# A change to a kernel

A Trainium2 kernel in raw Bass. Each change is traced through the code before it is run; then its result is given, and at the end why.

## The inputs

From the reference program:

~~~python
kernel_name = 'mk_recurrent_d2_jaxref_r8_1ca995'
~~~

The reference program's inputs, by name, type and shape:

~~~text
L0_attn_x: float32 [16, 256, 128]
L0_attn_W: float32 [128, 128]
L0_attn_b: float32 [128]
L0_ffn_shared_gate: float32 [256, 128]
L0_ffn_shared_up: float32 [256, 128]
L0_ffn_shared_down: float32 [128, 256]
L0_ffn_gate_w: float32 [8, 128, 256]
L0_ffn_up_w: float32 [8, 128, 256]
L0_ffn_down_w: float32 [8, 256, 128]
L0_ffn_router_w: float32 [8, 128]
L0_ffn_routing_bias: float32 [8]
L1_attn_Wqkv: float32 [128, 128]
L1_attn_temp: float32 [16, 1]
L1_attn_Wout: float32 [128, 128]
L1_attn_bout: float32 [128]
L1_ffn_Wp1: float32 [128, 128]
L1_ffn_bp1: float32 [128]
L1_ffn_Wp2: float32 [128, 8]
L1_ffn_bp2: float32 [8]
L1_ffn_W1: float32 [8, 128, 256]
L1_ffn_b1: float32 [8, 256]
L1_ffn_W2: float32 [8, 256, 128]
L1_ffn_b2: float32 [8, 128]
L1_ffn_Wo: float32 [128, 128]
L1_ffn_bo: float32 [128]
~~~

## The kernel

This version passes the check below.

~~~python
from contextlib import ExitStack
import numpy as np
import concourse.bass as bass
from concourse import mybir
F32 = mybir.dt.float32
BF16 = mybir.dt.bfloat16
I32 = mybir.dt.int32
U32 = mybir.dt.uint32
ALU = mybir.AluOpType
ACT = mybir.ActivationFunctionType
AX = mybir.AxisListType.X
NB = 16
NT = 32
NE = 8
NU = 71
NG = 18
ROW = 130
NOWHERE = 1 << 20
EPS = 1e-5
CW, _c = {}, 0
for _n, _w in [("ident", 128), ("dist", 512), ("upper", 128), ("e8", 256), ("unit", 72), ("head", 16)]:
    CW[_n] = (_c, _c + _w)
    _c += _w
CK = _c
AW, _c = {}, 0
for _n, _w in [("w0", 128), ("router", 8), ("rbias", 8), ("b0", 1)]:
    AW[_n] = (_c, _c + _w)
    _c += _w
AK = _c
DW, _c = {}, 0
for _n, _w in [("qkv", 128), ("wout", 128), ("wp1", 128), ("wp2", 8), ("bp1", 1), ("bp2", 8), ("temp", 16),
               ("bout", 128), ("wo", 128), ("bo", 128)]:
    DW[_n] = (_c, _c + _w)
    _c += _w
DK = _c
EK = 516
class Line:
    def __init__(self, sem):
        self.sem, self.count, self.steps, self.past = sem, 0, [], {}
    def wait(self, *toks):
        for t in toks:
            if t is None:
                continue
            if isinstance(t, list):
                self.wait(*t)
                continue
            sem, v = t
            if self.past.get(sem.name, 0) < v:
                self.past[sem.name] = v
                self.steps.append(lambda e, s=sem, n=v: e.wait_ge(s, n))
    def do(self, fn, *toks):
        self.wait(*toks)
        self.steps.append(fn)
    def tell(self, fn, *toks):
        self.wait(*toks)
        self.count += 1
        self.steps.append(lambda e, f=fn: f(e).then_inc(self.sem, 1))
        return (self.sem, self.count)
    def dma(self, fn, box, *toks):
        self.wait(*toks)
        box[1] += 16
        self.steps.append(lambda e, f=fn, s=box[0]: f(e).then_inc(s, 16))
        return (box[0], box[1])
    def run(self, e):
        for s in self.steps:
            s(e)
def mm(out, lhsT, rhs, start=True, stop=True):
    return lambda e: e.matmul(out, lhsT, rhs, start=start, stop=stop)
def tr(out, in_, ident):
    return lambda e: e.transpose(out, in_, ident)
def act(out, in_, func, bias=0.0, scale=1.0, accum=None):
    if accum is None:
        return lambda e: e.activation(out, in_, func, bias=bias, scale=scale)
    return lambda e: e.activation(out, in_, func, bias=bias, scale=scale, accum_out=accum)
def cp(out, in_):
    return lambda e: e.tensor_copy(out, in_)
def tt(out, a, b, op):
    return lambda e: e.tensor_tensor(out, a, b, op)
def ts(out, a, s1, s2=None, op0=ALU.mult, op1=None):
    if op1 is None:
        return lambda e: e.tensor_scalar(out, a, s1, None, op0)
    return lambda e: e.tensor_scalar(out, a, s1, s2, op0, op1)
def stt(out, a, s, b, op0, op1):
    return lambda e: e.scalar_tensor_tensor(out=out, in0=a, scalar=s, in1=b, op0=op0, op1=op1)
def ttr(out, a, b, op0, op1, init, accum):
    return lambda e: e.tensor_tensor_reduce(out, a, b, 1.0, init, op0, op1, accum)
def red(out, a, op, negate=False):
    if negate:
        return lambda e: e.tensor_reduce(out, a, AX, op, negate=True)
    return lambda e: e.tensor_reduce(out, a, AX, op)
def rcp(out, a):
    return lambda e: e.reciprocal(out, a)
def scan(out, a, b):
    return lambda e: e.tensor_tensor_scan(out, a, b, 0.0, ALU.mult, ALU.add)
def bc(ap, shape):
    return ap.unsqueeze(len(shape) - 1).broadcast_to(shape)
def program(nc, D, out):
    with ExitStack() as ctx:
        def sb(name, shape, dt=F32):
            return ctx.enter_context(nc.sbuf_tensor(name, shape, dt))
        def sem(name):
            return ctx.enter_context(nc.semaphore(name))
        X = sb("X", [128, NT, 128])
        XA = sb("XA", [128, NT, ROW])
        XB = sb("XB", [128, NT, ROW])
        XT = sb("XT", [128, NT * 128])
        FT = sb("FT", [128, NT * 128])
        F = sb("F", [128, NT, 128])
        S = sb("S", [128, NT, 128])
        SH = sb("SH", [128, NT, 128])
        C = sb("C", [128, CK])
        WA = sb("WA", [128, AK])
        WB = sb("WB", [128, 768])
        WE = sb("WE", [128, NE * 768])
        WD = sb("WD", [128, DK])
        DI = sb("DI", [128, 64], I32)
        E = sb("E", [128, 2, 2, 256])
        PR = sb("PR", [128, 2, 2, 256])
        PT = sb("PT", [128, 2, 2, 256])
        ST = sb("ST", [128, NT, 6])
        MV = sb("MV", [128, NT, 2])
        RS = sb("RS", [128, NT])
        NM = sb("NM", [128, NT])
        SU = sb("SU", [128, NT])
        EPSB = sb("EPSB", [128, 1])
        BFC = sb("BFC", [128, 3, 256], BF16)
        RW = sb("RW", [128, 12, 32])
        POS = sb("POS", [128, 2, NT], I32)
        NI = sb("NI", [128, 2, 8], I32)
        EU = sb("EU", [128, 72])
        EUI = sb("EUI", [128, 72], I32)
        ONE = sb("ONE", [128, 256])
        ZB = sb("ZB", [128, ROW])
        XS = sb("XS", [128, 4, 4, ROW])
        XG = sb("XG", [128, 2, 512])
        HT = sb("HT", [128, 3, 256])
        YS = sb("YS", [128, 8, 128])
        SG = FT[:, 0:1536].rearrange("p (a b) -> p a b", a=3)
        HH = FT[:, 1536:3072].rearrange("p (a b) -> p a b", a=3)
        XB_flat = XB[:, :, :].rearrange("p t r -> p (t r)")
        xs_flat = XS[:, :, :, :].rearrange("p a b c -> p (a b c)")
        xg_flat = XG[:, :, :].rearrange("p a b -> p (a b)")
        R8 = xs_flat[:, 0:2048].rearrange("p (a b) -> p a b", a=8)
        WS = xs_flat[:, 0:4 * EK].rearrange("p (a b) -> p a b", a=4)
        UC = xg_flat[:, 0:504].rearrange("p (u e) -> p u e", e=7)
        JK = xg_flat.rearrange("p (a b) -> p a b", a=4)
        PXP = YS[:, :, :].rearrange("p (a b) d -> p a b d", a=2)
        WE2 = WE[:, 0:4096]
        YC = [T.rearrange("p (b q d) -> p b q d", b=8, q=4) for T in (XB_flat[:, 0:4096], WE2)]
        OT = WE[:, 4096:5120].rearrange("p (a b) -> p a b", a=2)
        LG = WE[:, 5120:5632].rearrange("p (t h) -> p t h", h=16)
        HB = WE[:, 5632:5888].rearrange("p (b h) -> p b h", h=16)
        MX = WE[:, 5888:5952].rearrange("p (s t) -> p s t", s=2)
        SM = sb("SM", [128, 8, 32])
        A1 = sb("A1", [128, 16])
        SEL = sb("SEL", [8, 2, 5, 8])
        SELI = sb("SELI", [8, 2, 8], U32)
        BO3 = sb("BO3", [128, 128])
        PS = [ctx.enter_context(nc.psum_tensor(f"PS{i}", [128, 512], F32)) for i in range(8)]
        xs = nc.dram_tensor("xs_scratch", [NG * 4 * 128, ROW], F32, kind="Internal").ap()
        yc = nc.dram_tensor("yc_scratch", [NB * 128 * 4, 128], F32, kind="Internal").ap()
        def c_(n):
            return C[:, CW[n][0]:CW[n][1]]
        def a_(n):
            return WA[:, AW[n][0]:AW[n][1]]
        def d_(n):
            return WD[:, DW[n][0]:DW[n][1]]
        ident = c_("ident")
        pe, dve, sc, po, sp = (Line(sem(n)) for n in ("pe", "dve", "act", "pool", "sp"))
        box = {}
        def dsem(name):
            if name not in box:
                box[name] = [sem("d_" + name), 0]
            return box[name]
        def load(dst, src, name, *toks):
            return sp.dma(lambda e: e.dma_start(dst, src), dsem(name), *toks)
        def tile(T, t, n=1):
            return T[:, t * 128:(t + n) * 128]
        free = [None] * 8
        x_in = []
        def load_x(c):
            for b in (2 * c, 2 * c + 1):
                tok = load(X[:, 2 * b:2 * b + 2, :].rearrange("p i d -> p (i d)"),
                           D["x"][b].rearrange("(p i) d -> p (i d)", i=2), f"x{c}")
            x_in.append(tok)
        load_x(0)
        l_id = load(C[:, 0:128], D["consts"][:, 0:128], "id")
        l_wa = load(WA[:, :], D["wa"], "wa")
        load_x(1)
        for c in range(2, 8):
            load_x(c)
        l_c = load(C[:, 128:CK], D["consts"][:, 128:CK], "c")
        l_di = load(DI[:, :], D["dest"], "di")
        z1 = po.tell(lambda e: e.memset(ZB[:, :], 0.0))
        z2 = po.tell(lambda e: e.memset(ZB[:, 128:129].bitcast(I32), NOWHERE), z1)
        l_fill = load(xs.rearrange("(u p) r -> p u r", p=128), ZB[:, :].unsqueeze(1).broadcast_to([128, NG * 4, ROW]),
                      "fill", z2, x_in)
        l_wb = load(WB[:, :], D["wb"], "wb")
        l_we = load(WE[:, :], D["we"], "we")
        l_wd = load(WD[:, :], D["wd"], "wd")
        k_eps = po.tell(lambda e: e.memset(EPSB[:, :], EPS))
        k_one = po.tell(lambda e: e.memset(ONE[:, :], 1.0))
        k_bf1 = po.tell(lambda e: e.memset(BFC[:, 1, :], 1.0))
        def stats(T, t0, n, *toks):
            def one(t):
                return lambda e: e.bn_stats(ST[:, t, :], T[:, t, :])
            def two_(t):
                return lambda e: e.bn_aggr(MV[:, t, :], ST[:, t, :])
            a = [dve.tell(one(t), *toks) for t in range(t0, t0 + n)]
            return [dve.tell(two_(t), a[t - t0]) for t in range(t0, t0 + n)][-1]
        xt_done, xa_done, xb_done, sd_done = [], [], [], []
        def spread_in(c):
            t0 = 4 * c
            mv = stats(X, t0, 4, x_in[c])
            sd_done.append(sc.tell(act(RS[:, t0:t0 + 4], MV[:, t0:t0 + 4, 1], ACT.Sqrt, bias=EPSB[:, :]), mv, k_eps))
        def norm_in(c):
            t0 = 4 * c
            rs = dve.tell(rcp(RS[:, t0:t0 + 4], RS[:, t0:t0 + 4]), sd_done[c])
            for t in range(t0, t0 + 4):
                xa = dve.tell(ts(XA[:, t, 0:128], X[:, t, :], MV[:, t, 0:1], RS[:, t:t + 1], ALU.subtract, ALU.mult), rs)
            xa_done.append(xa)
        def turn_in(c):
            k = c % 2
            for j in range(4):
                tok = pe.tell(tr(PS[k][:, j * 128:(j + 1) * 128], XA[:, 4 * c + j, 0:128], ident), xa_done[c], l_id, free[k])
            free[k] = sc.tell(act(tile(XT, 4 * c, 4), PS[k][:, :], ACT.Copy), tok)
            xt_done.append(free[k])
        ft_done, f_done = [], []
        def logits(c):
            for t in range(4 * c, 4 * c + 4):
                tok = pe.tell(mm(PS[2][:, 8 * t:8 * t + 8], tile(XT, t), a_("router")), xt_done[c], l_wa)
            return tok
        def project(c):
            k = 3 + c % 2
            ft = pe.tell(mm(PS[k][:, :], a_("w0"), tile(XT, 4 * c, 4)), free[k])
            free[k] = sc.tell(act(tile(FT, 4 * c, 4), PS[k][:, :], ACT.Identity, bias=a_("b0")), ft, l_wa)
            ft_done.append(free[k])
        def turn_f(c):
            k = 5 + c % 2
            for j in range(4):
                tok = pe.tell(tr(PS[k][:, j * 128:(j + 1) * 128], tile(FT, 4 * c + j), ident), ft_done[c], free[k])
            free[k] = sc.tell(act(F[:, 4 * c:4 * c + 4, :], PS[k][:, :].rearrange("p (t d) -> p t d", d=128), ACT.Copy), tok)
            f_done.append(free[k])
        EARLY = 4
        spread_in(0)
        for i in range(8 + 2):
            if i + 1 < 8:
                spread_in(i + 1)
            if i < 8:
                norm_in(i)
            if 1 <= i < 9:
                turn_in(i - 1)
            if 2 <= i:
                lg = logits(i - 2)
                if i - 2 < EARLY:
                    project(i - 2)
            if 3 <= i < EARLY + 3:
                turn_f(i - 3)
        for c in range(8):
            xb_done.append(po.tell(cp(XB[:, 4 * c:4 * c + 4, 0:128], XA[:, 4 * c:4 * c + 4, 0:128]), xa_done[c]))
        def et(ap):
            return ap.rearrange("p (e t) -> p e t", e=NE)
        def te(ap):
            return ap.rearrange("p (e t) -> p t e", e=NE)
        def over_e(ap):
            return ap.unsqueeze(1).broadcast_to([128, NE, NT])
        lgs, prob, eq, cand, oh1, oh2, ex, pos = (R8[:, i, :] for i in range(8))
        m1, m2, i1, i2, rw, w1, w2 = (RW[:, i, :] for i in range(7))
        base = RW[:, 8:12, :].rearrange("p a b -> p (a b)")
        n_e, pad, cum, corr = (base[:, 8 * i:8 * i + 8] for i in range(4))
        upper = dve.tell(cp(BFC[:, 0, 0:128], c_("upper")), l_c)
        q = dve.tell(tt(et(lgs), PS[2][:, 0:256].rearrange("p (t e) -> p e t", e=NE), bc(a_("rbias"), [128, NE, NT]),
                        ALU.add), lg, l_wa)
        free[2] = q
        q = sc.tell(act(prob, lgs, ACT.Sigmoid), q)
        for c in range(EARLY, 8):
            project(c)
            if c > EARLY:
                turn_f(c - 1)
        turn_f(7)
        dve.do(cp(XA[:, :, 128].bitcast(I32), DI[:, 0:32]), l_di, xa_done)
        cols = dve.tell(cp(XB[:, :, 128].bitcast(I32), DI[:, 32:64]))
        def top(p, m, i, oh, tok):
            tok = dve.tell(red(m, te(p), ALU.max), tok)
            tok = dve.tell(tt(et(eq), et(p), over_e(m), ALU.is_equal), tok)
            tok = dve.tell(tt(cand, eq, c_("e8"), ALU.mult), tok)
            tok = dve.tell(red(i, te(cand), ALU.min), tok)
            return dve.tell(tt(et(oh), et(c_("e8")), over_e(i), ALU.is_equal), tok)
        q = top(prob, m1, i1, oh1, q)
        q = dve.tell(stt(lgs, oh1, -2.0, prob, ALU.mult, ALU.add), q)
        q = top(lgs, m2, i2, oh2, q)
        mask = dve.tell(tt(BFC[:, 2, :], oh1, oh2, ALU.add), q)
        r1 = pe.tell(mm(PS[7][:, 0:256], BFC[:, 0, 0:128], BFC[:, 2, :]), mask, upper, free[7])
        r2 = pe.tell(mm(PS[7][:, 256:512], BFC[:, 1, 0:128], BFC[:, 2, :]), k_bf1)
        within, total = PS[7][:, 0:256], PS[7][:, 256:512]
        w = dve.tell(tt(rw, m1, m2, ALU.add))
        w = dve.tell(rcp(rw, rw), w)
        dve.do(tt(XA[:, :, 129], m1, rw, ALU.mult), w, *xa_done)
        cols = dve.tell(tt(XB[:, :, 129], m2, rw, ALU.mult))
        q = dve.tell(scan(cand, ONE[:, :], total), r2, k_one)
        q = dve.tell(tt(ex, cand, total, ALU.subtract), q)
        q = dve.tell(tt(n_e, et(cand)[:, :, 31], et(ex)[:, :, 0], ALU.subtract), q)
        q = dve.tell(ts(NI[:, 0, :], n_e, 127.0, None, ALU.add), q)
        q = dve.tell(ts(NI[:, 1, :], NI[:, 0, :], -128, None, ALU.bitwise_and), q)
        q = dve.tell(cp(pad, NI[:, 1, :]), q)
        cq = dve.tell(scan(cum, ONE[:, 0:8], pad), q)
        q = dve.tell(tt(corr, cum, pad, ALU.subtract), cq)
        q = dve.tell(tt(corr, corr, et(ex)[:, :, 0], ALU.subtract), q)
        free[7] = dve.tell(tt(pos, within, ex, ALU.add), q)
        q = dve.tell(tt(et(pos), et(pos), bc(corr, [128, NE, NT]), ALU.add), free[7])
        q1 = dve.tell(tt(oh1, oh1, pos, ALU.mult), q)
        q2 = dve.tell(tt(oh2, oh2, pos, ALU.mult), q)
        dve.do(red(w1, te(oh1), ALU.add), q1)
        q = dve.tell(red(w2, te(oh2), ALU.add), q2)
        places = dve.tell(cp(POS[:, :, :], RW[:, 5:7, :]), q)
        q = dve.tell(tt(UC[:, :, :], bc(c_("unit"), [128, 72, 7]), cum[:, 0:7].unsqueeze(1).broadcast_to([128, 72, 7]),
                        ALU.is_ge), cq)
        q = dve.tell(red(EU[:, :], UC[:, :, :], ALU.add), q)
        experts = dve.tell(ts(EUI[:, :], EU[:, :], 768.0, None, ALU.mult), q)
        def scatter(dst, idx, src, name, bound, *toks):
            return po.dma(lambda e: e.indirect_dma_start(
                out=dst, out_offset=bass.IndirectOffsetOnAxis(ap=idx, axis=0), in_=src, in_offset=None,
                bounds_check=bound, oob_is_err=False), dsem(name), *toks)
        po.wait(places, cols, l_fill, *xb_done)
        for t in range(NT):
            scatter(xs, POS[:, 0, t:t + 1], XA[:, t, :], "disp", NG * 4 * 128 - 1)
            dispatched = scatter(xs, POS[:, 1, t:t + 1], XB[:, t, :], "disp", NG * 4 * 128 - 1)
        sc_done, ex_done, pt_done = {}, {}, {}
        pv_read, s_done = {}, {}
        def scores(b):
            k = b % 2
            for i in range(2):
                tok = pe.tell(mm(PS[k][:, i * 256:(i + 1) * 256], tile(FT, 2 * b + i), tile(FT, 2 * b, 2)),
                              ft_done[b // 2], free[k])
            for i in range(2):
                t = 2 * b + i
                e1 = dve.tell(ttr(E[:, k, i, :], PS[k][:, i * 256:(i + 1) * 256],
                                  c_("dist")[:, i * 256:(i + 1) * 256], ALU.add, ALU.max, -3.0e38, RW[:, 7, t:t + 1]),
                              tok, l_c, ex_done.get(b - 2))
            free[k] = e1
            nm = dve.tell(ts(NM[:, 2 * b:2 * b + 2], RW[:, 7, 2 * b:2 * b + 2], -1.0), e1)
            for i in range(2):
                t = 2 * b + i
                tok = sc.tell(act(PR[:, k, i, :], E[:, k, i, :], ACT.Exp, bias=NM[:, t:t + 1], accum=SU[:, t:t + 1]),
                              nm, pt_done.get(b - 2))
            ex_done[b] = tok
            sc_done[b] = dve.tell(rcp(SU[:, 2 * b:2 * b + 2], SU[:, 2 * b:2 * b + 2]), tok)
        def turn_p(b):
            k, kb = 3 + b % 2, b % 2
            for j in range(2):
                for i in range(2):
                    tok = pe.tell(tr(PS[k][:, j * 256 + i * 128:j * 256 + (i + 1) * 128],
                                     PR[:, kb, i, j * 128:(j + 1) * 128], ident), ex_done[b], free[k])
            pt_done[b] = tok
            free[k] = dve.tell(cp(PT[:, kb, :, :], PS[k][:, :].rearrange("p (j i) -> p j i", j=2)), tok, pv_read.get(b - 2))
        def mix(b):
            k, kb = 5 + b % 2, b % 2
            for i in range(2):
                for j in range(2):
                    tok = pe.tell(mm(PS[k][:, i * 128:(i + 1) * 128], PT[:, kb, j, i * 128:(i + 1) * 128],
                                     F[:, 2 * b + j, :], start=j == 0, stop=j == 1),
                                  free[3 + b % 2], free[k], f_done[b // 2])
            pv_read[b] = tok
            for i in range(2):
                t = 2 * b + i
                free[k] = sc.tell(act(S[:, t, :], PS[k][:, i * 128:(i + 1) * 128], ACT.Copy, scale=SU[:, t:t + 1]),
                                  tok, sc_done[b])
            s_done[b] = free[k]
        for i in range(NB + 2):
            if i < NB:
                scores(i)
            if 1 <= i < NB + 1:
                turn_p(i - 1)
            if i >= 2:
                mix(i - 2)
        h_done, h_read, sg_read, ehr, sh_done = {}, {}, {}, {}, {}
        def up(j):
            c, f = divmod(j, 2)
            k = 2 * (j % 2)
            g = pe.tell(mm(PS[k][:, :], WB[:, f * 128:(f + 1) * 128], tile(XT, 4 * c, 4)), l_wb, free[k])
            u = pe.tell(mm(PS[k + 1][:, :], WB[:, 256 + f * 128:256 + (f + 1) * 128], tile(XT, 4 * c, 4)), free[k + 1])
            free[k] = sc.tell(act(SG[:, j % 3, :], PS[k][:, :], ACT.Silu), g, sg_read.get(j - 3), sc_done[NB - 1],
                              sg_read.get(("e", NU - 1)))
            free[k + 1] = dve.tell(tt(HH[:, j % 3, :], SG[:, j % 3, :], PS[k + 1][:, :], ALU.mult), u, free[k],
                                   h_read.get(j - 3), ehr.get(NU - 1))
            sg_read[j] = h_done[j] = free[k + 1]
        def down(c):
            k = 4 + c % 2
            for t in range(4):
                for f in range(2):
                    tok = pe.tell(mm(PS[k][:, t * 128:(t + 1) * 128], HH[:, (2 * c + f) % 3, t * 128:(t + 1) * 128],
                                     WB[:, 512 + f * 128:512 + (f + 1) * 128], start=f == 0, stop=f == 1),
                                  h_done[2 * c + 1], free[k])
            h_read[2 * c] = h_read[2 * c + 1] = tok
            free[k] = sc.tell(act(SH[:, 4 * c:4 * c + 4, :], PS[k][:, :].rearrange("p (t d) -> p t d", d=128), ACT.Copy), tok)
            sh_done[c] = free[k]
        def shared(c0, c1):
            for j in range(2 * c0, 2 * c1):
                up(j)
                if j % 2 == 0 and j > 2 * c0:
                    down(j // 2 - 1)
            down(c1 - 1)
        LATE = 5
        shared(0, LATE)
        JL = 2 * LATE - 1
        xs_in, xs_read, xg_done, xg_read = {}, {}, {}, {}
        eh_done, ht_done, ht_read, y_out = {}, {}, {}, {}
        ys_done = {}
        nu = [min(4, NU - 4 * g) for g in range(NG)]
        def fetch(g):
            n = nu[g]
            xs_in[g] = load(XS[:, g % 4, 0:n, :], xs[g * 512:g * 512 + n * 128, :].rearrange("(u p) r -> p u r", p=128),
                            f"xs{g % 4}", dispatched, xs_read.get(g - 4), y_out.get(4 * (g - 4) + 3))
        def turn_x(g):
            for j in range(nu[g]):
                tok = pe.tell(tr(PS[6][:, j * 128:(j + 1) * 128], XS[:, g % 4, j, 0:128], ident), xs_in[g], free[6])
            xs_read[g] = tok
            free[6] = sc.tell(act(XG[:, g % 2, 0:nu[g] * 128], PS[6][:, 0:nu[g] * 128], ACT.Copy), tok, xg_read.get(g - 2))
            xg_done[g] = free[6]
        reg = {}
        def pick(u):
            def f(e):
                reg[u] = e.value_load(EUI[0:1, u:u + 1], min_val=0, max_val=7 * 768)
            pe.do(f, experts, l_we)
        def gate_up(u):
            g, j = divmod(u, 4)
            k = u % 3
            pick(u)
            tok = pe.tell(lambda e: e.matmul(PS[k][:, :], XG[:, g % 2, j * 128:(j + 1) * 128], WE[:, bass.ds(reg[u], 512)],
                                             start=True, stop=True), xg_done[g], free[k])
            if j == nu[g] - 1:
                xg_read[g] = tok
            a = sc.tell(act(SG[:, u % 3, 0:256], PS[k][:, 0:256], ACT.Silu), tok, sg_read.get(("e", u - 3)), sg_read[JL])
            free[k] = dve.tell(tt(HH[:, u % 3, 0:256], SG[:, u % 3, 0:256], PS[k][:, 256:512], ALU.mult), a,
                               ehr.get(u - 3), h_read[JL])
            sg_read[("e", u)] = eh_done[u] = free[k]
        def turn_h(u):
            k = 3 + u % 2
            for f in range(2):
                tok = pe.tell(tr(PS[k][:, f * 128:(f + 1) * 128], HH[:, u % 3, f * 128:(f + 1) * 128], ident),
                              eh_done[u], free[k])
            ehr[u] = tok
            free[k] = dve.tell(cp(HT[:, u % 3, :], PS[k][:, 0:256]), tok, ht_read.get(u - 3))
            ht_done[u] = free[k]
        def down_e(u):
            g, j = divmod(u, 4)
            k = (5, 7)[u % 2]
            for f in range(2):
                tok = pe.tell(lambda e, f=f: e.matmul(PS[k][:, 0:128], HT[:, u % 3, f * 128:(f + 1) * 128],
                                                      WE[:, bass.ds(reg[u] + (512 + f * 128), 128)],
                                                      start=f == 0, stop=f == 1), ht_done[u], free[k])
            ht_read[u] = tok
            free[k] = sc.tell(act(YS[:, u % 8, :], PS[k][:, 0:128], ACT.Copy, scale=XS[:, g % 4, j, 129:130]), tok,
                              y_out.get(u - 8))
            ys_done[u] = free[k]
            y_out[u] = scatter(yc, XS[:, g % 4, j, 128:129].bitcast(U32), YS[:, u % 8, :], f"y{u % 8}", NB * 128 * 4 - 1,
                               ys_done[u])
        for g in range(3):
            fetch(g)
        turn_x(0)
        for u in range(NU + 3):
            if u < NU:
                gate_up(u)
                if u % 4 == 2 and u // 4 + 1 < NG:
                    turn_x(u // 4 + 1)
                if u % 4 == 3 and u // 4 + 3 < NG:
                    fetch(u // 4 + 3)
            if 2 <= u < NU + 2:
                turn_h(u - 2)
            if u >= 3:
                down_e(u - 3)
        routed = [y_out[u] for u in range(NU - 8, NU)]
        NC = 8
        WT, W2, XNB = FT, WE2, SH
        yin, added, gated, rooted = {}, {}, {}, {}
        x1_done, x1_mid, xn_done, xt1_done = {}, {}, {}, {}
        HALF = 4
        bo3 = dve.tell(ts(BO3[:, :], d_("bo"), 0.3), l_wd)
        half_b = dve.tell(ts(d_("bout"), d_("bout"), 0.5), l_wd)
        def four(T, c):
            return T[:, 4 * c:4 * c + 4, 0:128]
        def collect(c):
            for b in (2 * c, 2 * c + 1):
                yin[c] = load(YC[b // 8][:, b % 8, :, :].rearrange("p q d -> p (q d)"),
                              yc.rearrange("(b p q) d -> b p (q d)", b=NB, q=4)[b], f"yt{c}", routed, dispatched)
        def results(c):
            y = YC[c // 4][:, 2 * (c % 4):2 * (c % 4) + 2, :, :].rearrange("p b (i s) d -> p b i s d", s=2)
            return y[:, :, :, 0, :], y[:, :, :, 1, :]
        def end0(c):
            y = results(c)
            a = dve.tell(tt(four(F, c).rearrange("p (b i) d -> p b i d", b=2), y[0], y[1], ALU.add), yin[c],
                         pv_read[NB - 1])
            added[c] = dve.tell(tt(four(SH, c), four(SH, c), four(F, c), ALU.add), a, sh_done[c])
            gated[c] = sc.tell(act(four(F, c), four(SH, c), ACT.Silu), added[c])
        def down_late(c):
            k = c - LATE + 4
            for t in range(4):
                for f in range(2):
                    h_read[2 * c] = h_read[2 * c + 1] = pe.tell(
                        mm(PS[k][:, t * 128:(t + 1) * 128], HH[:, (2 * c + f) % 3, t * 128:(t + 1) * 128],
                           WB[:, 512 + f * 128:512 + (f + 1) * 128], start=t == 0 and f == 0, stop=False),
                        h_done[2 * c + 1], free[k])
        def end0_late(c):
            k = c - LATE + 4
            for s in range(2):
                tok = pe.tell(mm(PS[k][:, :], ident, results(c)[s], start=False, stop=s == 1), yin[c])
            added[c] = tok
            free[k] = gated[c] = sc.tell(act(four(F, c), PS[k][:, :].rearrange("p (t d) -> p t d", d=128), ACT.Silu),
                                         tok, pv_read[NB - 1])
        def rest0(c):
            m = po.tell(tt(four(F, c), four(F, c), four(S, c), ALU.mult), gated[c], s_done[NB - 1])
            if c % 2:
                m = po.tell(tt(four(X, c), four(X, c), four(F, c), ALU.add), m)
            x1_done[c] = m
        def stats1(c):
            if c % 2 == 0:
                x1_done[c] = dve.tell(tt(four(X, c), four(X, c), four(F, c), ALU.add), x1_done[c])
            x1_mid[c] = stats(X, 4 * c, 4, x1_done[c])
        def root1(c, n=1):
            t = slice(4 * c, 4 * c + 4 * n)
            r = sc.tell(act(RS[:, t], MV[:, t, 1], ACT.Sqrt, bias=EPSB[:, :]), x1_mid[c + n - 1])
            for i in range(c, c + n):
                rooted[i] = r
        def norm1(c):
            r = slice(4 * c, 4 * c + 4)
            rs = dve.tell(rcp(RS[:, r], RS[:, r]), rooted[c])
            for t in range(4 * c, 4 * c + 4):
                xn_done[c] = dve.tell(ts(XA[:, t, 0:128], X[:, t, :], MV[:, t, 0:1], RS[:, t:t + 1], ALU.subtract,
                                         ALU.mult), rs)
        def turn1(c):
            k = c % 2
            for i in range(4):
                tok = pe.tell(tr(PS[k][:, i * 128:(i + 1) * 128], XA[:, 4 * c + i, 0:128], ident), xn_done[c], free[k])
            free[k] = sc.tell(act(tile(XT, 4 * c, 4), PS[k][:, :], ACT.Copy), tok)
            xt1_done[c] = free[k]
        N2, RN, DOT, SPI = (SM[:, i, 0:16] for i in range(4))
        HM = SM[:, 4, 0:16]
        hm = dve.tell(tt(HM, c_("head"), d_("temp"), ALU.mult), l_wd, l_c)
        w_done, hb_done, lg_done, px_done, px_read, ot_done, ot_read, s1_done, w2_read = ({} for _ in range(9))
        heads_in, heads_out, n2_done, heads_ps, sm_done = {}, {}, {}, {}, {}
        def w2v(b):
            return W2[:, b * 256:(b + 1) * 256]
        def proj(c):
            k = 2 + c % 2 if c < HALF else 6
            tok = pe.tell(mm(PS[k][:, :], d_("qkv"), tile(XT, 4 * c, 4)), xt1_done[c], l_wd, free[k])
            for h in range(2):
                b = 2 * c + h
                n2 = sc.tell(act(w2v(b), PS[k][:, h * 256:(h + 1) * 256], ACT.Square, accum=N2[:, b:b + 1]),
                             tok, [added[i] for i in range(4, NC)])
            free[k] = sc.tell(act(tile(WT, 4 * c, 4), PS[k][:, :], ACT.Copy), h_read[15])
            w_done[c] = free[k]
            n2_done[c] = n2
        def group(g):
            return range(HALF * g, HALF * (g + 1))
        def weigh(g):
            bb, n = slice(2 * HALF * g, 2 * HALF * (g + 1)), 2 * HALF
            r = dve.tell(ts(RN[:, bb], N2[:, bb], 1e-24, None, ALU.max), [n2_done[c] for c in group(g)])
            r = dve.tell(rcp(RN[:, bb], RN[:, bb]), r)
            hb_done[g] = dve.tell(tt(HB[:, bb, :], HM.unsqueeze(1).broadcast_to([128, n, 16]), bc(RN[:, bb], [128, n, 16]),
                                     ALU.mult), r, hm)
        def heads(g):
            k = (4, 7)[g]
            for i in range(4 * HALF):
                b = 2 * HALF * g + i // 2
                tok = pe.tell(mm(PS[k][:, i * 16:(i + 1) * 16], w2v(b)[:, i % 2 * 128:(i % 2 + 1) * 128], HB[:, b, :]),
                              hb_done[g], free[k])
            heads_ps[g] = tok
        def center(g):
            k, t = (4, 7)[g], slice(4 * HALF * g, 4 * HALF * (g + 1))
            lg = PS[k][:, 0:64 * HALF].rearrange("p (t h) -> p t h", h=16)
            m = dve.tell(red(MX[:, 0, t], lg, ALU.max), heads_ps[g])
            free[k] = dve.tell(tt(LG[:, t, :], lg, bc(MX[:, 0, t], [128, 4 * HALF, 16]), ALU.subtract), m)
            heads_in[g] = free[k]
        def soft(g):
            t = slice(4 * HALF * g, 4 * HALF * (g + 1))
            heads_out[g] = sc.tell(act(LG[:, t, :], LG[:, t, :], ACT.Exp), heads_in[g])
        def sums(g):
            t = slice(4 * HALF * g, 4 * HALF * (g + 1))
            m = dve.tell(red(MX[:, 1, t], LG[:, t, :], ALU.add), heads_out[g])
            sm_done[g] = dve.tell(rcp(MX[:, 1, t], MX[:, 1, t]), m)
        def share(c):
            t = slice(4 * c, 4 * c + 4)
            px_done[c] = dve.tell(tt(PXP[:, c % 2, :, :].rearrange("p i (h d) -> p i h d", d=8),
                                     bc(LG[:, t, :], [128, 4, 16, 8]),
                                     MX[:, 1, t].unsqueeze(2).unsqueeze(3).broadcast_to([128, 4, 16, 8]), ALU.mult),
                                  sm_done[c // HALF], px_read.get(c - 2))
        def spread(c):
            k, ks = c % 2, 7
            for i in range(4):
                tok = pe.tell(tr(PS[k][:, i * 128:(i + 1) * 128], PXP[:, c % 2, i, :], ident), px_done[c], free[k])
            for i in range(4):
                t2 = pe.tell(mm(PS[ks][:, i // 2:i // 2 + 1], PXP[:, c % 2, i, :], ONE[:, 0:1], start=i % 2 == 0,
                                stop=i % 2 == 1), free[ks])
            px_read[c] = t2
            bb = slice(2 * c, 2 * c + 2)
            q = dve.tell(ts(SPI[:, bb], PS[ks][:, 0:2], 1e-8, None, ALU.add), t2)
            free[ks] = q
            d = []
            for h in range(2):
                b = 2 * c + h
                d.append(dve.tell(ttr(JK[:, b % 4, :], PS[k][:, h * 256:(h + 1) * 256], w2v(b), ALU.mult, ALU.add, 0.0,
                                      DOT[:, b:b + 1]), tok))
            q = dve.tell(rcp(SPI[:, bb], SPI[:, bb]), q)
            q = dve.tell(tt(DOT[:, bb], DOT[:, bb], SPI[:, bb], ALU.mult), q, d)
            q = dve.tell(ts(DOT[:, bb], DOT[:, bb], 1.0, None, ALU.add), q)
            q = dve.tell(rcp(DOT[:, bb], DOT[:, bb]), q)
            for h in range(2):
                b = 2 * c + h
                free[k] = dve.tell(stt(OT[:, c % 2, h * 256:(h + 1) * 256], PS[k][:, h * 256:(h + 1) * 256],
                                       DOT[:, b:b + 1], tile(WT, 2 * b, 2), ALU.mult, ALU.mult),
                                   q, w_done[c], ot_read.get(c - 2))
            ot_done[c] = free[k]
        def out1(c):
            k = 7
            for i in range(4):
                tok = pe.tell(mm(PS[k][:, i * 128:(i + 1) * 128], OT[:, c % 2, i * 128:(i + 1) * 128], d_("wout")),
                              ot_done[c], free[k])
            ot_read[c] = tok
            free[k] = dve.tell(stt(four(S, c), PS[k][:, :].rearrange("p (i d) -> p i d", d=128), -0.5,
                                   d_("bout").unsqueeze(1).broadcast_to([128, 4, 128]), ALU.mult, ALU.add), tok, half_b)
            s1_done[c] = free[k]
        def select_in(g):
            tok = pe.tell(mm(PS[6][:, 0:8], d_("wp1"), XT[:, 255 + 2048 * g:2048 * (g + 1):256]), l_wd,
                          [xt1_done[c] for c in range(HALF * g, HALF * (g + 1))], free[6])
            a = sc.tell(act(A1[:, 8 * g:8 * g + 8], PS[6][:, 0:8], ACT.Gelu, bias=d_("bp1")), tok)
            free[6] = a
            return a
        def select_mid(g, a1):
            tok = pe.tell(mm(PS[6][0:8, 16:24], A1[:, 8 * g:8 * g + 8], d_("wp2")), a1, free[6])
            tok = dve.tell(tt(SEL[:, g, 0, :], PS[6][0:8, 16:24], d_("bp2")[0:8, :], ALU.add), tok)
            free[6] = tok
            tok = dve.tell(red(SEL[:, g, 1, 0:1], SEL[:, g, 0, :], ALU.max, negate=True), tok)
            sel_in[g] = sc.tell(act(SEL[:, g, 2, :], SEL[:, g, 0, :], ACT.Exp, bias=SEL[:, g, 1, 0:1],
                                    accum=SEL[:, g, 3, 0:1]), tok)
        def select_out(g):
            tok = dve.tell(rcp(SEL[:, g, 3, 0:1], SEL[:, g, 3, 0:1]), sel_in[g])
            tok = dve.tell(ts(SEL[:, g, 2, :], SEL[:, g, 2, :], SEL[:, g, 3, 0:1]), tok)
            tok = dve.tell(lambda e: e.max(SEL[:, g, 4, :], SEL[:, g, 2, :]), tok)
            chosen[g] = dve.tell(lambda e: e.max_index(SELI[:, g, :], SEL[:, g, 4, :], SEL[:, g, 2, :]), tok)
            experts1()
        sel_in, chosen, ws_in, ws_read = {}, {}, {}, {}
        def expert1(b):
            s, g = b % 4, b // 8
            def f(e):
                v = e.value_load(SELI[b % 8:b % 8 + 1, g, 0:1], min_val=0, max_val=7)
                return e.dma_start(WS[:, s, :], D["w1"][bass.ds(v, 1)].rearrange("o p k -> p (o k)"))
            ws_in[b] = sp.dma(f, dsem(f"ws{s}"), chosen[g], routed, ws_read.get(b - 4))
        def experts1():
            b = len(ws_in)
            while b < NB and b // 8 in chosen and (b < 4 or b - 4 in ws_read):
                expert1(b)
                b = len(ws_in)
        for c in range(NC):
            collect(c)
        for j in range(2 * LATE, 16):
            up(j)
            if j % 2 == 0 and j > 2 * LATE:
                down_late(j // 2 - 1)
            if j > 2 * LATE:
                end0(j - 2 * LATE - 1)
                rest0(j - 2 * LATE - 1)
            if j > 2 * LATE + 2:
                stats1(j - 2 * LATE - 3)
        down_late(7)
        for c in range(LATE, NC):
            end0_late(c)
            rest0(c)
        for i in range(3, HALF):
            stats1(i)
        root1(0, HALF)
        for c in range(HALF):
            norm1(c)
            turn1(c)
        a1 = select_in(0)
        for c in range(HALF):
            proj(c)
        weigh(0)
        for c in range(HALF, NC):
            stats1(c)
        select_mid(0, a1)
        heads(0)
        center(0)
        soft(0)
        root1(HALF, 4)
        select_out(0)
        sums(0)
        H1 = E
        RT = PT
        xnb_done, h1_done, h1_read, rt_done, rt_read, t_done = {}, {}, {}, {}, {}, {}
        def widen(c):
            xnb_done[c] = po.tell(tt(four(XNB, c), four(XA, c), BO3[:, :].unsqueeze(1).broadcast_to([128, 4, 128]), ALU.add),
                                  xn_done[c], bo3)
        def ff_up(b):
            k, s = 2 + b % 2, b % 4
            for f in range(2):
                tok = pe.tell(mm(PS[k][:, f * 256:(f + 1) * 256], WS[:, s, f * 128:(f + 1) * 128], tile(XT, 2 * b, 2)),
                              ws_in[b], free[k])
            for f in range(2):
                free[k] = sc.tell(act(H1[:, b % 2, f, :], PS[k][:, f * 256:(f + 1) * 256], ACT.Gelu,
                                      bias=WS[:, s, 512 + f:513 + f]), tok, h1_read.get(b - 2))
            h1_done[b] = free[k]
        def ff_down(b):
            k, s = 4, b % 4
            for f in range(2):
                tok = pe.tell(mm(PS[k][:, 0:256], WS[:, s, 256 + f * 128:256 + (f + 1) * 128], H1[:, b % 2, f, :],
                                 start=f == 0, stop=f == 1), h1_done[b], free[k])
            h1_read[b] = tok
            free[k] = sc.tell(act(RT[:, b % 2, 0, :], PS[k][:, 0:256], ACT.Identity, bias=WS[:, s, 514:515]), tok,
                              rt_read.get(b - 2))
            rt_done[b] = ws_read[b] = free[k]
            experts1()
        def ff_out(b):
            k, h, c = 6 if b == NB - 1 else 5, b % 2, b // 2
            for i in range(2):
                tok = pe.tell(mm(PS[k][:, (2 * h + i) * 128:(2 * h + i + 1) * 128], RT[:, b % 2, 0, i * 128:(i + 1) * 128],
                                 d_("wo")), rt_done[b], free[k])
            rt_read[b] = tok
            v = [PS[k][:, 256 * i:256 * i + 256].rearrange("p (i d) -> p i d", i=2) for i in range(2)]
            if c == NC - 1:
                t_done[b] = dve.tell(stt(XNB[:, 2 * b:2 * b + 2, :], v[h], 0.3, XNB[:, 2 * b:2 * b + 2, :], ALU.mult, ALU.add),
                                     tok, xnb_done[c])
                free[k] = t_done[b]
            elif h == 1:
                free[k] = dve.tell(stt(four(XNB, c), PS[k][:, :].rearrange("p (i d) -> p i d", i=4), 0.3,
                                       four(XNB, c), ALU.mult, ALU.add), tok, xnb_done[c])
                t_done[b - 1] = t_done[b] = free[k]
        stored = []
        def end1(b, n, last):
            r = slice(2 * b, 2 * b + 2 * n)
            g = sc.tell(act(F[:, r, :], XNB[:, r, :], ACT.Tanh, scale=0.5), t_done[b])
            g = dve.tell(stt(F[:, r, :], F[:, r, :], 1.0, XNB[:, r, :], ALU.add, ALU.mult), g)
            e = dve if last else po
            m = e.tell(tt(F[:, r, :], F[:, r, :], S[:, r, :], ALU.mult), g, s1_done[b // 2])
            a = e.tell(tt(X[:, r, :], X[:, r, :], F[:, r, :], ALU.add), m)
            for i in range(b, b + n):
                stored.append(load(out[i].rearrange("(p i) d -> p (i d)", i=2),
                                   X[:, 2 * i:2 * i + 2, :].rearrange("p i d -> p (i d)"), "out", a))
        for c in range(NC):
            if c < HALF:
                widen(c)
        def shares():
            c = len(px_done)
            while c < NC and c // HALF in sm_done and (c < 2 or c - 2 in px_read):
                share(c)
                c = len(px_done)
        shares()
        for b in range(NB + 3):
            if b < 4:
                norm1(HALF + b)
                turn1(HALF + b)
            if b == 4:
                a1 = select_in(1)
                weigh(1)
            if b == 5:
                select_mid(1, a1)
                center(1)
                soft(1)
                select_out(1)
                sums(1)
                shares()
                for c in range(HALF, NC):
                    widen(c)
            if b % 2 == 0 and b < NB:
                spread(b // 2)
                shares()
            if b < NB:
                ff_up(b)
            if b % 2 == 1 and b < NB:
                out1(b // 2)
            if b == 4:
                heads(1)
            if b < 4:
                proj(HALF + b)
            if 1 <= b < NB + 1:
                ff_down(b - 1)
            if 2 <= b < NB + 2:
                ff_out(b - 2)
            if b >= 4 and b % 2 == 0 and b < NB + 2:
                end1(b - 4, 2, False)
            if b >= NB + 1:
                end1(b - 3, 1, True)
        sp.wait(stored[-1], dispatched, l_fill, [y_out[u] for u in range(NU)])
        block = ctx.enter_context(nc.Block())
        @block.sync
        def _(e):
            sp.run(e)
        @block.tensor
        def _(e):
            pe.run(e)
        @block.vector
        def _(e):
            dve.run(e)
        @block.scalar
        def _(e):
            sc.run(e)
        @block.gpsimd
        def _(e):
            po.run(e)
def constants():
    p = np.arange(128)
    c = np.zeros((128, CK), np.float32)
    def put(name, a):
        c[:, CW[name][0]:CW[name][1]] = a
    put("ident", np.eye(128, dtype=np.float32))
    i = 2 * p[:, None, None, None] + np.arange(2)[None, :, None, None]
    j = 2 * p[None, None, None, :] + np.arange(2)[None, None, :, None]
    put("dist", (np.clip(np.abs(i - j), 0, 10).astype(np.float32) * np.float32(0.01)).reshape(128, 512))
    put("upper", (p[:, None] < p[None, :]).astype(np.float32))
    put("e8", np.repeat(np.arange(8) - 8, 32).astype(np.float32)[None, :])
    put("unit", (128 * np.arange(72)).astype(np.float32)[None, :])
    put("head", (p[:, None] // 8 == np.arange(16)[None, :]).astype(np.float32))
    t = np.arange(NT)
    slot0 = ((t[None, :] // 2 * 128 + p[:, None]) * 4 + 2 * (t[None, :] % 2)).astype(np.int32)
    return c, np.concatenate([slot0, slot0 + 1], axis=1).astype(np.int32)
def layout(a):
    def rep(v):
        return np.broadcast_to(v.reshape(1, -1), (128, v.size))
    def halves(m):
        return np.concatenate([m[0:128], m[128:256]], axis=1)
    consts, dest = constants()
    wa = np.concatenate([a["L0_attn_W"].T, a["L0_ffn_router_w"].T, rep(a["L0_ffn_routing_bias"]),
                         a["L0_attn_b"].reshape(128, 1)], axis=1)
    wb = np.concatenate([a["L0_ffn_shared_gate"].T, a["L0_ffn_shared_up"].T, halves(a["L0_ffn_shared_down"].T)], axis=1)
    we = np.concatenate([np.concatenate([a["L0_ffn_gate_w"][e], a["L0_ffn_up_w"][e], halves(a["L0_ffn_down_w"][e])], axis=1)
                         for e in range(8)], axis=1)
    temp = a["L1_attn_temp"].reshape(16)
    wd = np.concatenate([a["L1_attn_Wqkv"].T, a["L1_attn_Wout"].T, a["L1_ffn_Wp1"], a["L1_ffn_Wp2"],
                         a["L1_ffn_bp1"].reshape(128, 1), rep(a["L1_ffn_bp2"]), rep(temp), rep(a["L1_attn_bout"]),
                         a["L1_ffn_Wo"], rep(a["L1_ffn_bo"])], axis=1)
    w1 = np.stack([np.concatenate([a["L1_ffn_W1"][e], halves(a["L1_ffn_W2"][e]), a["L1_ffn_b1"][e].reshape(2, 128).T,
                                   a["L1_ffn_b2"][e].reshape(128, 1), np.zeros((128, 1), np.float32)], axis=1)
                   for e in range(8)])
    return {"x": a["L0_attn_x"], "consts": consts, "dest": dest, "wa": wa, "wb": wb, "we": we, "wd": wd, "w1": w1}
def kernel(**inputs):
    import concourse.bacc as bacc
    from concourse.bass_utils import run_bass_kernel_spmd as run
    nc = bacc.Bacc("TRN2", target_bir_lowering=False, num_devices=1)
    arrays = {n: np.ascontiguousarray(v) for n, v in layout({k: np.asarray(v) for k, v in inputs.items()}).items()}
    aps = {n: nc.dram_tensor(f"in_{n}", v.shape, mybir.dt.from_np(v.dtype), kind="ExternalInput").ap()
           for n, v in arrays.items()}
    out = nc.dram_tensor("out_0", (16, 256, 128), F32, kind="ExternalOutput").ap()
    program(nc, aps, out)
    r = run(nc, [{f"in_{n}": v for n, v in arrays.items()}], core_ids=[0])
    return r.results[0]["out_0"]
~~~

## The check

Each version is built for the chip and then run in the instruction-level simulator with its race detector on. The run must end, and the outputs must be finite and agree with the reference within bounds. A version can fail by a data race, a semaphore race, a deadlock, NaN or inf, wrong values, a read of memory that it has not written, or a refusal by the build. The simulator fills memory that was never written with NaN and refuses most reads of bytes that still belong to an earlier tile.

## Change 1, to the kernel above

~~~diff
--- before.py
+++ after.py
@@ -656,35 +656,40 @@
             up(j)
             if j % 2 == 0 and j > 2 * LATE:
                 down_late(j // 2 - 1)
-            if j > 2 * LATE:
-                end0(j - 2 * LATE - 1)
-                rest0(j - 2 * LATE - 1)
-            if j > 2 * LATE + 2:
-                stats1(j - 2 * LATE - 3)
+            if j >= 13:
+                end0(j - 13)
+                rest0(j - 13)
         down_late(7)
+        for c in range(3, LATE):
+            end0(c)
+            rest0(c)
         for c in range(LATE, NC):
             end0_late(c)
             rest0(c)
-        for i in range(3, HALF):
-            stats1(i)
+        for c in range(HALF):
+            stats1(c)
         root1(0, HALF)
         for c in range(HALF):
             norm1(c)
             turn1(c)
         a1 = select_in(0)
-        for c in range(HALF):
-            proj(c)
+        proj(0)
+        proj(1)
+        select_mid(0, a1)
+        proj(2)
+        proj(3)
+        stats1(HALF)
+        select_out(0)
         weigh(0)
-        for c in range(HALF, NC):
-            stats1(c)
-        select_mid(0, a1)
         heads(0)
+        stats1(HALF + 1)
         center(0)
         soft(0)
+        stats1(HALF + 2)
+        stats1(HALF + 3)
         root1(HALF, 4)
-        select_out(0)
         sums(0)
-        H1 = E
+        H1 = [T[:, i, :, :] for T in (E, PR) for i in range(2)]
         RT = PT
         xnb_done, h1_done, h1_read, rt_done, rt_read, t_done = {}, {}, {}, {}, {}, {}
         def widen(c):
@@ -696,13 +701,13 @@
                 tok = pe.tell(mm(PS[k][:, f * 256:(f + 1) * 256], WS[:, s, f * 128:(f + 1) * 128], tile(XT, 2 * b, 2)),
                               ws_in[b], free[k])
             for f in range(2):
-                free[k] = sc.tell(act(H1[:, b % 2, f, :], PS[k][:, f * 256:(f + 1) * 256], ACT.Gelu,
-                                      bias=WS[:, s, 512 + f:513 + f]), tok, h1_read.get(b - 2))
+                free[k] = sc.tell(act(H1[b % 4][:, f, :], PS[k][:, f * 256:(f + 1) * 256], ACT.Gelu,
+                                      bias=WS[:, s, 512 + f:513 + f]), tok, h1_read.get(b - 4))
             h1_done[b] = free[k]
         def ff_down(b):
             k, s = 4, b % 4
             for f in range(2):
-                tok = pe.tell(mm(PS[k][:, 0:256], WS[:, s, 256 + f * 128:256 + (f + 1) * 128], H1[:, b % 2, f, :],
+                tok = pe.tell(mm(PS[k][:, 0:256], WS[:, s, 256 + f * 128:256 + (f + 1) * 128], H1[b % 4][:, f, :],
                                  start=f == 0, stop=f == 1), h1_done[b], free[k])
             h1_read[b] = tok
             free[k] = sc.tell(act(RT[:, b % 2, 0, :], PS[k][:, 0:256], ACT.Identity, bias=WS[:, s, 514:515]), tok,
@@ -760,11 +765,13 @@
                 shares()
                 for c in range(HALF, NC):
                     widen(c)
+            if b == 0:
+                ff_up(b)
             if b % 2 == 0 and b < NB:
                 spread(b // 2)
                 shares()
-            if b < NB:
-                ff_up(b)
+            if b + 1 < NB:
+                ff_up(b + 1)
             if b % 2 == 1 and b < NB:
                 out1(b // 2)
             if b == 4:
~~~

### Trace

1. Hunks in the diff's order.
 a. Late loop, j = 10..15: `end0`/`rest0` run from `j >= 13` for c = j-13 = 0,1,2, and the in-loop `stats1` goes. Touches F, SH, X, XB/WE2.
 b. After `down_late(7)`: `end0`/`rest0` for c = 3,4, then the late chunks, then `stats1` for 0..3.
 c. `select_mid(0)` sits between `proj(1)` and `proj(2)`; `select_out(0)` precedes `weigh(0)`; `stats1(4..7)` is spread among heads, center and soft. Touches banks 2, 3, 4, 6, SEL, SELI, MV, ST, HB.
 d. `H1` becomes four [128,2,256] views, E0, E1, PR0, PR1, indexed `b % 4`, with wait `h1_read.get(b - 4)`.
 e. In the last loop `ff_up(0)` moves before `spread(0)`, and `ff_up(b + 1)` replaces `ff_up(b)`. Touches banks 2/3, WS, XT, H1.

2. Is every chunk still finished once? The old loop gave `end0(j-11)` for j = 11..15, so c = 0..4. The new one gives 0,1,2 at j = 13,14,15, then 3,4. Chunks 5..7 use `end0_late`. `stats1` covers 0..3, then 4,5,6,7. `root1(0, HALF)` reads `x1_mid[3]` and `root1(HALF, 4)` reads `x1_mid[7]`; DVE increments its own semaphore in FIFO order, so those counts include the earlier chunks. Coverage is complete.

3. Does later `end0` expose a buffer? `end0(c)` writes F after `yin[c]` and `pv_read[NB - 1]`, and SH after `sh_done[c]`. The DVE work now ahead of it is `up(j)`, which writes HH after `h_read.get(j - 3)`. For j = 13 that is `h_read[10]`, set by `down_late(5)` at j = 12, before `up(13)`. For j = 15, `h_read[12]` comes from `down_late(6)` at j = 14. Neither depends on end0.

4. Does `proj` overwrite WE2 while YC[1] is being read? Its Square waits on `[added[i] for i in range(4, NC)]`; `added[4]` is now made after the loop but still before `proj(0)`, and 5..7 are PE tokens. The WT copy waits on `h_read[15]`. Both waits stand.

5. Does `norm1(c)` overwrite XA under the dispatch scatters? `collect` waits for `dispatched`, and DVE waits on `yin` in `end0(0..4)`, all ahead of `norm1(0)`. MV and ST are written and read on DVE, plus ScalarE through `sd_done` and `rooted`. For even c, `stats1` adds X and passes the new `x1_done[c]` to bn_stats; for odd c the Pool's token is the wait. Closed by those tokens.

6. `select_mid(0, a1)` between projections: its matmul writes PS[6][0:8,16:24] after `free[6]`, which is a1, the Gelu that read PS[6]. The projections there use `k = 2 + c % 2`, so bank 6 is untouched. Its `start` clears bits of bank 6 only, where no group is open. DVE sets `free[6]`, and `proj(4)` in the last loop waits on it. ScalarE's Exp sets `sel_in[0]` before `select_out(0)` asks for it.

7. `select_out(0)` calls `experts1()`: `ws_in` is empty and `0 in chosen`, so experts 0..3 are loaded. Each waits on `chosen[g]` and `routed`; WS aliases XS, and `routed` covers the last y scatters that read XS and YS. The SP queue still has all `collect` loads ahead. `weigh(0)` then reads N2 after `n2_done` 0..3, `heads(0)` uses bank 4 after `gated[5]`, and `center(0)` after `heads_ps[0]`. `stats1(5)` between them touches neither bank nor HB. No key is read before it is set.

8. H1 slots. Are the PR halves free at their first Gelu write? PR was written by layer-0 Exp on ScalarE and read by PE transposes in `turn_p`. `ff_up(2)` writes PR0 after `tok`, a PE count made long after. The Trainium skill's TensorE page says matmuls start and complete in program order, so that count covers the transposes. E was written by DVE and read by ScalarE Exp, which waited on `nm`. `T[:, i, :, :]` then `[:, f, :]` is [128,256], as the PSUM half is. SBUF output from ACT and SBUF moving operand for PE are both legal.

9. H1 reuse. At trip b, `ff_up(b + 1)` needs `h1_read[b - 3]`.
 - b = 0: `ff_up(0)`, `ff_up(1)` go to E0, E1, no previous reader in this phase.
 - b = 3: `ff_up(4)` writes E0 and waits on `h1_read[0]`, set by `ff_down(0)` at b = 1.
 - b = 7: `ff_up(8)` waits on `h1_read[4]`, set at b = 5.
 - b = 14: `ff_up(15)` waits on `h1_read[11]`, set at b = 12.
 - b = 15: `b + 1 < NB` fails; `ff_down(15)` at b = 16 finds `h1_done[15]`.
 A `.get` returning None where a wait was needed does not occur.

10. Is `ws_in[b + 1]` present when `ff_up(b + 1)` is traced? Expert b+1 is enqueued once `ws_read[b - 3]` is set, in `ff_down(b - 3)` at trip b-2. For b = 3, expert 4 was enqueued at trip 1. For b = 7, expert 8 needs `chosen[1]` and `ws_read[4]`: `select_out(1)` is traced at trip 5 before `ff_down(4)` at trip 5. It exists by trip 7. Slot reuse waits on `ws_read[b - 4]`, a ScalarE count after both the Gelu reading the biases and the Identity that waited for the PE reads. One load per `ws{s}` semaphore is in flight.

11. `ff_up` carries no `xt1_done`; does PE already know XT? Chunk 4 is first read by `ff_up(8)` at trip 7, and PE waited on `xt1_done[4]` in `proj(4)` at trip 0. Chunk 7 is read by `ff_up(14)` at trip 13, after `proj(7)` at trip 3. Chunks 0..3 were waited on in `select_in(0)`.

12. Banks in the last loop: `ff_up(b + 1)` takes 2 + (b+1)%2 after `free[k]` from the Gelu of `ff_up(b - 1)`; bank 2 for `ff_up(0)` waits for `proj(2)`'s copy. `spread` uses 0/1 and 7, `out1` 7, `ff_down` 4, `ff_out` 5/6, late `proj` 6. With `ff_up(0)` ahead of `spread(0)`, no bank is shared.

13. Can a cycle of waits form? Each `Line` runs in trace order, and every token used was returned earlier in that trace, SP loads and stores included. Waits therefore only point backward; `ws_in[b+1]` depends on `ff_down(b-3)`, traced earlier. No cycle is possible.

14. Weighing: arithmetic is unchanged, sizes do not grow, and each moved read has its writer ahead. The riskiest new access is the Gelu write into the PR halves one block ahead, closed by `h1_read.get(b - 4)` and, for first use, by the PE token `tok`. The forecast is that the version should pass; the remaining doubt is an alias missed among the many overlaid views.

Verdict before the run: it passes the check (chance of passing: 93 in 100).

### Result

The version passed the check.

## Why change 1 passed

A near version failed with a data race:

~~~text
RaceCondition: Single-core race (core 0)
WRITE(E) without proper synchronization with prior op READ(E) which is PE instruction #861, but this WRITE is only synchronized with PE instructions through #855.
Prior Instruction I-3352 :  PE Matmult out=[dt.float32@PS4_set:[[512, 128], [1, 256]]] in=[dt.float32@E_set:[[1024, 128], [1, 256]], dt.float32@XS_set+256:[[2080, 128], [1, 128]]] start_tensor_calc=True stop_tensor_calc=False tile_size=(128, 128) tile_position=(0, 0)  update:S[pe]++1
[cut]
~~~

From that version to this one:

~~~diff
--- before.py
+++ after.py
@@ -690,5 +690,5 @@
         root1(HALF, 4)
         sums(0)
-        H1 = E
+        H1 = [T[:, i, :, :] for T in (E, PR) for i in range(2)]
         RT = PT
         xnb_done, h1_done, h1_read, rt_done, rt_read, t_done = {}, {}, {}, {}, {}, {}
@@ -702,11 +702,11 @@
                               ws_in[b], free[k])
             for f in range(2):
-                free[k] = sc.tell(act(H1[:, b % 2, f, :], PS[k][:, f * 256:(f + 1) * 256], ACT.Gelu,
-                                      bias=WS[:, s, 512 + f:513 + f]), tok, h1_read.get(b - 2))
+                free[k] = sc.tell(act(H1[b % 4][:, f, :], PS[k][:, f * 256:(f + 1) * 256], ACT.Gelu,
+                                      bias=WS[:, s, 512 + f:513 + f]), tok, h1_read.get(b - 4))
             h1_done[b] = free[k]
         def ff_down(b):
             k, s = 4, b % 4
             for f in range(2):
-                tok = pe.tell(mm(PS[k][:, 0:256], WS[:, s, 256 + f * 128:256 + (f + 1) * 128], H1[:, b % 2, f, :],
+                tok = pe.tell(mm(PS[k][:, 0:256], WS[:, s, 256 + f * 128:256 + (f + 1) * 128], H1[b % 4][:, f, :],
                                  start=f == 0, stop=f == 1), h1_done[b], free[k])
             h1_read[b] = tok
~~~

The fragile place is the early issue `ff_up(b + 1)`: at trip b it is traced before `ff_down(b-1)`. With four H1 views, `ff_up(b+1)` writes view (b+1)%4, whose last reader is `ff_down(b-3)`. That ran at trip b-2, so `h1_read.get(b - 4)` (argument b+1) returns a PE token and ScalarE waits on it.

The near version kept `H1[:, b % 2, f, :]` and `h1_read.get(b - 2)`. There `ff_up(b+1)` asked for `h1_read[b-1]`, which `ff_down(b-1)` sets only later in trip b. `.get` gave None and no wait was emitted.

The message shows it: the prior read is a PS4 matmul on E at offset 0 with `XS_set+256`, an `ff_down` on weight slot 0. PE #855 to #861 fits trip 1: the last `ff_up(2)` matmul, four `out1(0)`, one `proj(5)`, then the first `ff_down(0)` matmul. The lines shown do not name the writer; the Gelu of `ff_up(2)` fits, since it waits on that last `ff_up(2)` matmul and writes E slot 0.

The kernel before the change used the same two slots safely, because `ff_up(b)` came after `ff_down(b-2)` in the trace. The deciding rule comes from the code: a token must be recorded before the `.get` that needs it.

The trace in hindsight. The forecast was right. Step 9 decided it: its trips (`h1_read[0]` at 1, `h1_read[4]` at 5, `h1_read[11]` at 12) recount correctly, and it tests for `.get` returning None, the fault of the near run.

Step 11 has one false phrase: "Chunk 4 is first read by ff_up(8) at trip 7". PE first reads it in `proj(4)` at trip 0, with `select_in(1)` at trip 4 also earlier. Its conclusion stands, since that read carries the `xt1_done[4]` wait.

In step 12, "no bank is shared" holds for banks 2 and 3, which `ff_up` alone uses in that loop, but not for every bank. The step's own list puts `spread` and `out1` both on bank 7, and it leaves out `turn1` on banks 0/1; there the `free[k]` waits keep the order.

The pass settles, for the simulator, the doubt in step 14 about a missed alias; no chip run is shown.

To carry over. When a producer is moved one block ahead of its consumer's trace position, recompute for each trip whether every `.get(b - n)` token already exists, and check that the slot count matches the new distance.
